# A change to a kernel

A Trainium2 kernel in Tile. Each change is traced through the code before it is run; then its result is given, and at the end why.

## The inputs

From the reference program:

~~~python
kernel_name = 'mk_seq_postln_d2_jaxref_r4_2a3e0e'
~~~

The reference program's inputs, by name, type and shape:

~~~text
L0_attn_x: float32 [8, 512, 256]
L0_attn_Wq: float32 [256, 256]
L0_attn_Wk: float32 [256, 256]
L0_attn_Wv: float32 [256, 256]
L0_attn_Wo: float32 [256, 256]
L0_ffn_w_red: float32 [256, 16]
L0_ffn_wg: float32 [8, 16]
L0_ffn_W1: float32 [8, 256, 512]
L0_ffn_b1: float32 [8, 512]
L0_ffn_W2: float32 [8, 512, 256]
L0_ffn_b2: float32 [8, 256]
L1_attn_qkv_w: float32 [256, 768]
L1_attn_qkv_b: float32 [768]
L1_attn_rq_w: float32 [256, 64]
L1_attn_rq_b: float32 [64]
L1_attn_rkv_w: float32 [256, 128]
L1_attn_rkv_b: float32 [128]
L1_attn_rout_w: float32 [64, 256]
L1_attn_rout_b: float32 [256]
L1_attn_out_w: float32 [256, 256]
L1_attn_out_b: float32 [256]
L1_attn_gl_w: float32 [16, 1]
L1_attn_gr_w: float32 [16, 1]
L1_ffn_ln_g: float32 [256]
L1_ffn_ln_b: float32 [256]
L1_ffn_bn_g: float32 [256]
L1_ffn_bn_b: float32 [256]
L1_ffn_bn_mean: float32 [256]
L1_ffn_bn_var: float32 [256]
L1_ffn_Wr: float32 [256, 8]
L1_ffn_br: float32 [8]
L1_ffn_W_down: float32 [8, 256, 64]
L1_ffn_b_down: float32 [8, 64]
L1_ffn_W_up: float32 [8, 64, 256]
L1_ffn_b_up: float32 [8, 256]
~~~

## The kernel

This version passes the check below. Lines that stand in the diff are not repeated here, as marked.

~~~python
from contextlib import ExitStack
import numpy as np
import concourse.bass as bass
import concourse.tile as tile
from concourse import mybir
from concourse.masks import make_identity
from concourse._compat import with_exitstack
F32 = mybir.dt.float32
I32 = mybir.dt.int32
AF = mybir.ActivationFunctionType
ALU = mybir.AluOpType
AX = mybir.AxisListType
PSUM = bass.MemoryType.PSUM
P = 128
S = 512
NT = S // P
D = 256
NC = D // P
HD = 16
E = 8
HID = 512
NHC = HID // P
LD = 64
NLAT = 64
LH = 4
# ... lines 26 to 32 stand in the diff
    nb = a["x"].shape[0]
# ... lines 34 to 51 stand in the diff
        t = pool.tile(shape, F32, tag=name, name=name)
        (eng or nc.sync).dma_start(t, src)
        return t
    def rows(ap):
        return ap.rearrange("(c p) n -> p c n", p=P)
    def column(ap):
        return ap.rearrange("(c p) -> p c", p=P)
    def spread(ap, n):
        return ap.unsqueeze(0).to_broadcast([P, n])
    ident = const.tile([P, P], F32, tag="ident", name="ident")
    make_identity(nc, ident)
    x_next = xin.tile([P, NT, D], F32, tag="x", name="x_sb")
    nc.sync.dma_start(x_next, a["x"][0].rearrange("(t p) d -> p t d", p=P))
    wq0 = load([P, NC, D], rows(a["wqT"]), "wq0")
    wk0 = load([P, NC, D], rows(a["wkT"]), "wk0", nc.scalar)
    rot = load([P, P], a["c_rot"], "rot")
# ... lines 68 to 74 stand in the diff
    wg = load([E, HD], a["wg"], "wg")
    iota8 = load([P, E], a["c_iota8"], "iota8", nc.scalar)
    iotap = load([P, 1], a["c_iotap"], "iotap")
    b1p = wts.tile([P, HID], F32, tag="b1p", name="b1p")
    nc.gpsimd.memset(b1p, 0.0)
    nc.sync.dma_start(b1p[0:E, :], a["b1"])
    b2p = wts.tile([P, D], F32, tag="b2p", name="b2p")
    nc.gpsimd.memset(b2p, 0.0)
    nc.sync.dma_start(b2p[0:E, :], a["b2"])
    w1 = wts.tile([P, E, NC, HID], F32, tag="w1", name="w1")
    w2 = wts.tile([P, NHC, E, D], F32, tag="w2", name="w2")
    for e in range(E):
        eng = nc.sync if e % 2 == 0 else nc.scalar
        eng.dma_start(w1[:, e], rows(a["W1"][e]))
        eng.dma_start(w2[:, :, e, :], rows(a["W2"][e]))
    wqkv = load([P, NC, 3 * D], rows(a["qkv_w"]), "wqkv")
# ... lines 91 to 96 stand in the diff
    rkvw = load([P, NC, 2 * LD], rows(a["rkv_w"]), "rkvw", nc.scalar)
    rkb = load([LD, 1], a["rkv_b"][0:LD].unsqueeze(1), "rkb")
    rvb = load([P, LD], spread(a["rkv_b"][LD : 2 * LD], LD), "rvb", nc.scalar)
    maskl = load([P, NT, NLAT], a["c_maskl"], "maskl")
    latblk = load([LD, LH], a["c_latblk"], "latblk", nc.scalar)
    rvblk = load([P, 2, LD], a["c_rvblk"], "rvblk")
    routw = load([LD, D], a["rout_w"], "routw", nc.scalar)
    routb = load([P, NC], column(a["rout_b"]), "routb")
    hblk = load([P, P], a["c_hblk"], "hblk", nc.scalar)
    wo1 = load([P, NC, D], rows(a["out_w"]), "wo1")
    ob = load([P, D], spread(a["out_b"], D), "ob", nc.scalar)
    glr = wts.tile([P, 2], F32, tag="glr", name="glr")
    for h in range(P // HD):
        nc.sync.dma_start(glr[h * HD : (h + 1) * HD, 0:1], a["gl_w"])
        nc.scalar.dma_start(glr[h * HD : (h + 1) * HD, 1:2], a["gr_w"])
    lng = load([P, NC], column(a["ln_g"]), "lng")
    lnb = load([P, NC], column(a["ln_b"]), "lnb", nc.scalar)
    bng = load([P, NC], column(a["bn_g"]), "bng")
    bnb = load([P, NC], column(a["bn_b"]), "bnb", nc.scalar)
    bnm = load([P, NC], column(a["bn_mean"]), "bnm")
    bnv = load([P, NC], column(a["bn_var"]), "bnv", nc.scalar)
    wr = load([P, NC, E], rows(a["Wr"]), "wr")
    br = load([P, E], spread(a["br"], E), "br", nc.scalar)
    wdown = a["W_down"].rearrange("e d h -> (e d) h")
    bdown = a["b_down"].rearrange("e (h u) -> (e h) u", u=1)
    wup = a["W_up"].rearrange("e h d -> (e h) d")
    bup = a["b_up"]
# ... lines 124 to 133 stand in the diff
        nc.gpsimd.tensor_scalar(dst, src, EPS, 1.0, ALU.add, ALU.mult)
        nc.gpsimd.tensor_tensor(dst, dst, neghalf.to_broadcast([P, n]), ALU.pow)
    wgsq = small.tile([E, HD], F32, tag="wgsq", name="wgsq")
    nc.vector.tensor_tensor(wgsq, wg, wg, ALU.mult)
    wgn = small.tile([E, 1], F32, tag="wgn", name="wgn")
    nc.vector.tensor_reduce(wgn, wgsq, AX.X, ALU.add)
    half = small.tile([E, 1], F32, tag="half", name="half")
    nc.gpsimd.memset(half, 0.5)
    nc.gpsimd.tensor_tensor(wgn, wgn, half, ALU.pow)
    nc.vector.tensor_scalar(wgn, wgn, 1e-4, None, ALU.max)
    nc.vector.reciprocal(wgn, wgn)
    nc.vector.tensor_scalar(wgsq, wg, wgn, None, ALU.mult)
    wgps = bank_m()
# ... lines 147 to 154 stand in the diff
    nc.vector.tensor_scalar(gr, hblk, glr[:, 1:2], None, ALU.mult)
    bna = const.tile([P, NC], F32, tag="bna", name="bna")
    rsqrt_eps(bna, bnv, NC)
    nc.vector.tensor_tensor(bna, bna, bng, ALU.mult)
    turn = [0]
    def evacuate(dst, src):
        turn[0] ^= 1
        if turn[0]:
            nc.scalar.copy(dst, src)
        else:
            nc.vector.tensor_copy(dst, src)
    def to_features(src, dst, evac=None):
        for c in range(NC):
            pt = bank_m()
            for t in range(NT):
                nc.tensor.transpose(
                    pt[:, t * P : (t + 1) * P], src[:, t, c * P : (c + 1) * P], ident
                )
            if evac is None:
                evacuate(dst[:, c, :], pt)
            else:
                evac(c, pt)
    def project_T(dst_ps, w, col, xT, m=P):
        for kc in range(NC):
            nc.tensor.matmul(
                dst_ps, w[:, kc, col : col + m], xT[:, kc, :],
                start=(kc == 0), stop=(kc == NC - 1),
            )
    def layernorm(dst, src):
        mv = small.tile([P, NT, 2], F32, tag="mv", name="mv")
        for t in range(NT):
            st = small.tile([P, 6], F32, tag="st", name="st", bufs=4)
            nc.vector.bn_stats(st, src[:, t, :])
            nc.vector.bn_aggr(mv[:, t, :], st)
        rs = small.tile([P, NT], F32, tag="rs", name="rs")
        rsqrt_eps(rs, mv[:, :, 1], NT)
        for t in range(NT):
            nc.vector.tensor_scalar(
                dst[:, t, :], src[:, t, :], mv[:, t, 0:1], rs[:, t : t + 1],
                ALU.subtract, ALU.mult,
            )
    def values(vp, w, col, xT, bias):
        for t in range(NT):
            ps = bank_m()
            for kc in range(NC):
                nc.tensor.matmul(
                    ps[:, 0:D], xT[:, kc, t * P : (t + 1) * P], w[:, kc, col : col + D],
                    start=(kc == 0), stop=(kc == NC - 1),
                )
            sv = ps[:, 0:D].rearrange("p (g u d) -> p g u d", u=2, d=HD)
            dv = vp[:, t].rearrange("p (g u) d -> p g u d", u=2)
            for u in range(2):
                dst, src = dv[:, :, u, u * HD : (u + 1) * HD], sv[:, :, u, :]
                if bias is None:
                    evacuate(dst, src)
                else:
                    bv = bias.rearrange("p (g u d) -> p g u d", u=2, d=HD)[:, :, u, :]
                    nc.vector.tensor_tensor(dst, src, bv, ALU.add)
    def softmax_row(seg, sc, mask, m, d):
        nc.vector.tensor_tensor_reduce(
            out=seg, in0=sc, in1=mask, scale=1.0, scalar=3.0e38,
# ... lines 216 to 289 stand in the diff
            for i in range(2):
                t = 2 * tt + i
                for kc in range(NC):
                    nc.tensor.matmul(
                        ps[:, i * D : (i + 1) * D], oT[:, kc, t * P : (t + 1) * P], w[:, kc, :],
                        start=(kc == 0), stop=(kc == NC - 1),
                    )
            nc.vector.tensor_tensor(
                dst[:, 2 * tt : 2 * tt + 2, :].rearrange("p t d -> p (t d)"), ps,
                res[:, 2 * tt : 2 * tt + 2, :].rearrange("p t d -> p (t d)"), ALU.add,
            )
    def first_argmax(dl, oh, n):
        eq = small.tile([P, n, E], F32, tag="eq", name="eq")
        nc.vector.tensor_scalar(eq, dl, 0.0, None, ALU.is_equal)
        io = iota8.unsqueeze(1).to_broadcast([P, n, E])
        nc.vector.tensor_tensor(eq, eq, io, ALU.mult)
        mn = small.tile([P, n], F32, tag="mn", name="mn")
        nc.vector.tensor_reduce(mn, eq, AX.X, ALU.min)
# ... lines 308 to 321 stand in the diff
                raw = tmp.tile([P, S], F32, tag="t", name="raw")
                nc.scalar.activation(raw, ps, AF.Copy, scale=scale)
                rp = bank_m()
                nc.tensor.matmul(rp, rot, raw, start=True, stop=True)
# ... lines 326 to 335 stand in the diff
        return x1
    def layer0_experts(x1):
        xT = feat.tile([P, NC, S], F32, tag="f", name="x1T")
        to_features(x1, xT)
        xr = bank_m()
        project_T(xr[0:HD, :], wred, 0, xT, HD)
        xr_sb = tmp.tile([P, S], F32, tag="t", name="xr_sb")
        evacuate(xr_sb[0:HD, :], xr[0:HD, :])
        lg = bank_m()
        for t in range(NT):
            nc.tensor.matmul(
                lg[:, t * E : (t + 1) * E], xr_sb[0:HD, t * P : (t + 1) * P], wgT,
                start=True, stop=True,
            )
        lgv = lg[:, 0 : NT * E].rearrange("p (t e) -> p t e", e=E)
        mx = small.tile([P, NT], F32, tag="lmx", name="lmx")
        nc.vector.tensor_reduce(mx, lgv, AX.X, ALU.max)
        dl = small.tile([P, NT, E], F32, tag="dl", name="dl")
        nc.vector.tensor_tensor(dl, lgv, mx.unsqueeze(2).to_broadcast([P, NT, E]), ALU.subtract)
        ex = small.tile([P, NT, E], F32, tag="ex", name="ex")
        nc.scalar.activation(ex, dl, AF.Exp)
        score = small.tile([P, NT], F32, tag="score", name="score")
        nc.vector.tensor_reduce(score, ex, AX.X, ALU.add)
        nc.vector.reciprocal(score, score)
        first_argmax(dl, ohp[:, :, 0:E], NT)
        oscore = small.tile([P, NT, E], F32, tag="oscore", name="oscore")
        nc.vector.tensor_tensor(
            oscore, ohp[:, :, 0:E], score.unsqueeze(2).to_broadcast([P, NT, E]), ALU.mult
        )
        ohT = tmp.tile([P, S], F32, tag="t", name="ohT")
        op = bank_m()
# ... lines 367 to 373 stand in the diff
            )
        for e in range(E):
            mk = bank_m()
            for t in range(NT):
# ... lines 378 to 384 stand in the diff
            for kc in range(NC):
                for hc in range(NHC):
                    nc.tensor.matmul(
                        hs[hc], w1[:, e, kc, hc * P : (hc + 1) * P], xm[:, kc, :],
                        start=False, stop=(e == E - 1 and kc == NC - 1),
                    )
        gTs = [feat.tile([P, 2, S], F32, tag="f", name="gT") for _ in range(NHC // 2)]
        for hc in range(NHC):
            nc.scalar.activation(gTs[hc // 2][:, hc % 2, :], hs[hc], AF.Gelu)
        x2 = tok.tile([P, NT, D], F32, tag="k", name="x2")
        for t in range(NT):
            ps = bank_m()
            nc.tensor.matmul(
                ps[:, 0:D], ohT[:, t * P : (t + 1) * P], b2p, start=True, stop=True
            )
            nc.vector.scalar_tensor_tensor(
                x2[:, t, :], ps[:, 0:D], score[:, t : t + 1], x1[:, t, :], ALU.mult, ALU.add
            )
            for ep in range(E // 2):
                ps = bank_m()
                for kc in range(NHC):
                    nc.tensor.matmul(
                        ps, gTs[kc // 2][:, kc % 2, t * P : (t + 1) * P],
                        w2[:, kc, 2 * ep : 2 * ep + 2, :].rearrange("p e d -> p (e d)"),
                        start=(kc == 0), stop=(kc == NHC - 1),
                    )
                for i in range(2):
                    e = 2 * ep + i
                    nc.vector.scalar_tensor_tensor(
                        x2[:, t, :], ps[:, i * D : (i + 1) * D], oscore[:, t, e : e + 1],
                        x2[:, t, :], ALU.mult, ALU.add,
                    )
        layernorm(x2, x2)
        return x2
    def latent(xT):
        pool = small.tile([P, NC, 2, NLAT], F32, tag="pool", name="pool", bufs=1)
        nc.vector.tensor_reduce(
            pool[:, :, 0, :], xT.rearrange("p c (l k) -> p c l k", k=S // NLAT), AX.X, ALU.add
        )
        nc.gpsimd.tensor_copy(pool[:, :, 1, :], pool[:, :, 0, :])
        ps = bank_m()
        for kc in range(NC):
            nc.tensor.matmul(
                ps[0:LD, 0:NLAT], rkvw[:, kc, 0:LD], pool[:, kc, 0, :],
                start=(kc == 0), stop=(kc == NC - 1),
            )
        rk = small.tile([LD, NLAT], F32, tag="rk", name="rk", bufs=1)
        nc.scalar.activation(rk, ps[0:LD, 0:NLAT], AF.Identity, bias=rkb, scale=NLAT / S)
        kbd = small.tile([LD, LH, NLAT], F32, tag="kbd", name="kbd", bufs=1)
        nc.vector.tensor_tensor(
            kbd, rk.unsqueeze(1).to_broadcast([LD, LH, NLAT]),
            latblk.unsqueeze(2).to_broadcast([LD, LH, NLAT]), ALU.mult,
        )
        ps = bank_m()
        for kc in range(NC):
            nc.tensor.matmul(
                ps[:, 0:LD], pool[:, kc].rearrange("p u l -> p (u l)"), rkvw[:, kc, LD : 2 * LD],
                start=(kc == 0), stop=(kc == NC - 1),
            )
        rv = small.tile([P, LD], F32, tag="rv", name="rv", bufs=1)
        nc.vector.scalar_tensor_tensor(rv, ps[:, 0:LD], NLAT / S, rvb, ALU.mult, ALU.add)
        rvbd = small.tile([P, 2, LD], F32, tag="rvbd", name="rvbd", bufs=1)
        nc.vector.tensor_tensor(
            rvbd, rv.unsqueeze(1).to_broadcast([P, 2, LD]), rvblk, ALU.mult
        )
# ... lines 450 to 459 stand in the diff
            )
            mx = small.tile([P, LH], F32, tag="mx", name="lat_mx", bufs=4)
            den = small.tile([P, LH], F32, tag="den", name="lat_den", bufs=4)
            for h in range(LH):
                softmax_row(
                    pl[:, t, h, :], sc[:, h * NLAT : (h + 1) * NLAT], maskl[:, t, :],
                    mx[:, h : h + 1], den[:, h : h + 1],
                )
            rd = small.tile([P, LH], F32, tag="rd", name="lat_rd", bufs=4)
            nc.vector.reciprocal(rd, den)
            if t == 0:
                nc.vector.tensor_scalar(rd, rd, rowm[:, 1:2], None, ALU.mult)
# ... lines 472 to 480 stand in the diff
                    pl[:, t, 2 * i : 2 * i + 2, :].rearrange("p h l -> p (h l)"), ident,
                )
            evacuate(plT[:, i, :], tp)
        ps = bank_m()
        for i in range(2):
            nc.tensor.matmul(
                ps[0:LD, :], rvbd[:, i, :], plT[:, i, :], start=(i == 0), stop=(i == 1)
            )
        lat = tmp.tile([P, S], F32, tag="t", name="lat")
        evacuate(lat[0:LD, :], ps[0:LD, :])
        rem = feat.tile([P, NC, S], F32, tag="f", name="rem")
        for c in range(NC):
            ps = bank_m()
            nc.tensor.matmul(
                ps, routw[:, c * P : (c + 1) * P], lat[0:LD, :], start=True, stop=True
            )
            nc.scalar.activation(rem[:, c, :], ps, AF.Identity, bias=routb[:, c : c + 1])
        return rem
# ... lines 499 to 519 stand in the diff
            nc.tensor.matmul(z, gl, oT[:, c, :], start=True, stop=False)
            nc.tensor.matmul(z, gr, rem[:, c, :], start=False, stop=True)
            g = tmp.tile([P, S], F32, tag="t", name="g")
            nc.scalar.activation(g, z, AF.Tanh, scale=0.5)
            nc.gpsimd.tensor_scalar(g, g, 0.5, 0.5, ALU.mult, ALU.add)
            nc.gpsimd.tensor_tensor(oT[:, c, :], oT[:, c, :], rem[:, c, :], ALU.subtract)
            nc.vector.tensor_tensor(oT[:, c, :], oT[:, c, :], g, ALU.mult)
            nc.gpsimd.tensor_tensor(oT[:, c, :], oT[:, c, :], rem[:, c, :], ALU.add)
        x3 = tok.tile([P, NT, D], F32, tag="k", name="x3")
        nc.gpsimd.tensor_tensor(x3, x2, ob.unsqueeze(1).to_broadcast([P, NT, D]), ALU.add)
        project_residual(oT, wo1, x3, x3)
        layernorm(x3, x3)
        return x3
    def layer1_expert(x3, b):
        zn = tok.tile([P, NT, D], F32, tag="k", name="zn")
        layernorm(zn, x3)
        zT = feat.tile([P, NC, S], F32, tag="f", name="zT")
        zs = small.tile([P, NC], F32, tag="zs", name="zs")
        def scaled(c, pt):
            nc.scalar.activation(
                zT[:, c, :], pt, AF.Identity, bias=lnb[:, c : c + 1], scale=lng[:, c : c + 1],
                accum_out=zs[:, c : c + 1],
            )
        to_features(zn, zT, scaled)
        nc.vector.scalar_tensor_tensor(zs, zs, 1.0 / S, bnm, ALU.mult, ALU.subtract)
        nc.vector.tensor_tensor(zs, zs, bna, ALU.mult)
        nc.vector.tensor_tensor(zs, zs, bnb, ALU.add)
        zb = tmp.tile([P, NC, P], F32, tag="t", name="zb")
        nc.vector.tensor_copy(zb, zs.unsqueeze(2).to_broadcast([P, NC, P]))
        lg = bank_m()
        for kc in range(NC):
            nc.tensor.matmul(
                lg[:, 0:E], zb[:, kc, :], wr[:, kc, :], start=(kc == 0), stop=(kc == NC - 1)
            )
        l1 = small.tile([P, E], F32, tag="l1", name="l1")
        nc.vector.tensor_tensor(l1, lg[:, 0:E], br, ALU.add)
        mx = small.tile([P, 1], F32, tag="l1mx", name="l1mx")
        nc.vector.tensor_reduce(mx, l1, AX.X, ALU.max)
        nc.vector.tensor_scalar(l1, l1, mx, None, ALU.subtract)
        ex = small.tile([P, E], F32, tag="l1ex", name="l1ex")
        gate = small.tile([P, 1], F32, tag="gate", name="gate")
        nc.scalar.activation(ex, l1, AF.Exp, accum_out=gate)
        nc.vector.reciprocal(gate, gate)
        ie = first_argmax(l1.unsqueeze(1), None, 1)
        fi = small.tile([P, 4], F32, tag="fi", name="fi")
        nc.vector.tensor_scalar(fi[:, 3:4], ie, float(E), None, ALU.add)
        nc.vector.scalar_tensor_tensor(fi[:, 0:1], fi[:, 3:4], float(D), iotap, ALU.mult, ALU.add)
        nc.vector.tensor_scalar(fi[:, 1:2], fi[:, 0:1], float(P), None, ALU.add)
        nc.vector.scalar_tensor_tensor(fi[:, 2:3], fi[:, 3:4], float(FH), iotap, ALU.mult, ALU.add)
        ii = small.tile([P, 4], I32, tag="ii", name="ii")
        nc.vector.tensor_copy(ii, fi)
        def gather(dst, src, i, n):
            nc.gpsimd.indirect_dma_start(
                out=dst, out_offset=None, in_=src,
                in_offset=bass.IndirectOffsetOnAxis(ap=ii[0:n, i : i + 1], axis=0),
            )
        wd = small.tile([P, NC, FH], F32, tag="wd", name="wd", bufs=1)
        for kc in range(NC):
            gather(wd[:, kc, :], wdown, kc, P)
        bd = small.tile([FH, 1], F32, tag="bd", name="bd", bufs=1)
        gather(bd, bdown, 2, FH)
        wu = small.tile([FH, D], F32, tag="wu", name="wu", bufs=1)
        gather(wu, wup, 2, FH)
        bu = small.tile([P, D], F32, tag="bu", name="bu", bufs=1)
        gather(bu, bup, 3, P)
        ps = bank_m()
        project_T(ps[0:FH, :], wd, 0, zT, FH)
        hT = tmp.tile([P, S], F32, tag="t", name="hT")
        nc.scalar.activation(hT[0:FH, :], ps[0:FH, :], AF.Relu, bias=bd)
        y = tok.tile([P, NT, D], F32, tag="k", name="y")
        for tt in range(NT // 2):
            ps = bank_m()
            for i in range(2):
                t = 2 * tt + i
                nc.tensor.matmul(
                    ps[:, i * D : (i + 1) * D], hT[0:FH, t * P : (t + 1) * P], wu,
                    start=True, stop=True,
                )
            yt = y[:, 2 * tt : 2 * tt + 2, :]
            nc.vector.tensor_tensor(
                yt, ps.rearrange("p (t d) -> p t d", d=D),
                bu.unsqueeze(1).to_broadcast([P, 2, D]), ALU.add,
            )
            yf = yt.rearrange("p t d -> p (t d)")
            nc.vector.scalar_tensor_tensor(
                yf, yf, gate, x3[:, 2 * tt : 2 * tt + 2, :].rearrange("p t d -> p (t d)"),
                ALU.mult, ALU.add,
            )
        layernorm(y, y)
        nc.sync.dma_start(out[b].rearrange("(t p) d -> p t d", p=P), y)
    for b in range(nb):
        x_sb = x_next
        if b + 1 < nb:
            x_next = xin.tile([P, NT, D], F32, tag="x", name="x_sb")
            nc.sync.dma_start(x_next, a["x"][b + 1].rearrange("(t p) d -> p t d", p=P))
        x1 = layer0_attention(x_sb)
        x2 = layer0_experts(x1)
        x3 = layer1_attention(x2)
        layer1_expert(x3, b)
def _constants():
    f = np.float32
    inv = (1.0 / np.power(f(10000.0), np.arange(0, HD, 2, dtype=f) / f(HD))).astype(f)
    ang = np.arange(S, dtype=f)[:, None] * inv[None, :]
    ang = np.tile(np.repeat(ang, 2, axis=1), (1, P // HD)).T
    rot = np.zeros((P, P), f)
    for i in range(0, P, 2):
        rot[i + 1, i] = -1.0
# ... lines 627 to 636 stand in the diff
    rvblk = np.zeros((P, 2, LD), f)
    for i in range(2):
        for u in range(2):
            h = 2 * i + u
# ... lines 641 to 647 stand in the diff
        "c_hblk": p[:, None] // HD == p[None, :] // HD,
        "c_iota8": np.broadcast_to(np.arange(E) - E, (P, E)),
        "c_iotap": p[:, None],
    }
    return {k: np.ascontiguousarray(v, dtype=f) for k, v in c.items()}
_NAMES = {
    "x": "L0_attn_x", "w_red": "L0_ffn_w_red", "wg": "L0_ffn_wg", "W1": "L0_ffn_W1",
    "b1": "L0_ffn_b1", "W2": "L0_ffn_W2", "b2": "L0_ffn_b2",
    "qkv_w": "L1_attn_qkv_w", "qkv_b": "L1_attn_qkv_b", "rq_w": "L1_attn_rq_w",
    "rq_b": "L1_attn_rq_b", "rkv_w": "L1_attn_rkv_w", "rkv_b": "L1_attn_rkv_b",
    "rout_w": "L1_attn_rout_w", "rout_b": "L1_attn_rout_b", "out_w": "L1_attn_out_w",
    "out_b": "L1_attn_out_b", "gl_w": "L1_attn_gl_w", "gr_w": "L1_attn_gr_w",
    "ln_g": "L1_ffn_ln_g", "ln_b": "L1_ffn_ln_b", "bn_g": "L1_ffn_bn_g", "bn_b": "L1_ffn_bn_b",
    "bn_mean": "L1_ffn_bn_mean", "bn_var": "L1_ffn_bn_var", "Wr": "L1_ffn_Wr", "br": "L1_ffn_br",
    "W_down": "L1_ffn_W_down", "b_down": "L1_ffn_b_down", "W_up": "L1_ffn_W_up",
    "b_up": "L1_ffn_b_up",
}
_TRANSPOSED = {
    "wqT": "L0_attn_Wq", "wkT": "L0_attn_Wk", "wvT": "L0_attn_Wv", "woT": "L0_attn_Wo",
}
def kernel(**inputs):
    import concourse.bacc as _bacc
    from concourse.bass_utils import run_bass_kernel_spmd as _run
    arrays = {k: np.ascontiguousarray(inputs[v]) for k, v in _NAMES.items()}
    arrays.update({k: np.ascontiguousarray(np.asarray(inputs[v]).T) for k, v in _TRANSPOSED.items()})
    arrays.update(_constants())
    nc = _bacc.Bacc("TRN2", target_bir_lowering=False, num_devices=1)
    feed, aps = {}, {}
    for k, v in arrays.items():
        feed[f"in_{k}"] = v
        aps[k] = nc.dram_tensor(f"in_{k}", v.shape, mybir.dt.from_np(v.dtype), kind="ExternalInput").ap()
    out = nc.dram_tensor("out_0", arrays["x"].shape, F32, kind="ExternalOutput").ap()
    with tile.TileContext(nc) as tc:
        postln_d2_kernel(tc, aps, out)
    r = _run(nc, [feed], core_ids=[0])
    return r.results[0]["out_0"]
~~~

## The check

Each version is built for the chip and then run in the instruction-level simulator with its race detector on. The run must end, and the outputs must be finite and agree with the reference within bounds. A version can fail by a data race, a semaphore race, a deadlock, NaN or inf, wrong values, a read of memory that it has not written, or a refusal by the build. The simulator fills memory that was never written with NaN and refuses most reads of bytes that still belong to an earlier tile. Tile gives a tile its slot at its first write; tiles of one tag take their slots in the order in which the code first writes them, while other ready work may be reordered; a deadlock over slots is found when the kernel is built.

## Change 1, to the kernel above

~~~diff
--- before.py
+++ after.py
@@ -26,7 +26,7 @@
 FH = 64
 EPS = 1e-5
 BIG = 1.0e30
-QSCALE = -0.25
+QSCALE = 0.25
 @with_exitstack
 def postln_d2_kernel(ctx: ExitStack, tc: tile.TileContext, a, out):
     nc = tc.nc
@@ -34,18 +34,19 @@
     const = ctx.enter_context(tc.tile_pool(name="const", bufs=1))
     wts = ctx.enter_context(tc.tile_pool(name="wts", bufs=1))
     xin = ctx.enter_context(tc.tile_pool(name="xin", bufs=2))
-    tok = ctx.enter_context(tc.tile_pool(name="tok", bufs=4))
-    feat = ctx.enter_context(tc.tile_pool(name="feat", bufs=5))
-    tmp = ctx.enter_context(tc.tile_pool(name="tmp", bufs=3))
-    ppool = ctx.enter_context(tc.tile_pool(name="ppool", bufs=2))
-    qmp = ctx.enter_context(tc.tile_pool(name="qmp", bufs=2))
-    xmp = ctx.enter_context(tc.tile_pool(name="xmp", bufs=2))
+    tok = ctx.enter_context(tc.tile_pool(name="tok", bufs=3))
+    feat = ctx.enter_context(tc.tile_pool(name="feat", bufs=4))
+    tmp = ctx.enter_context(tc.tile_pool(name="tmp", bufs=2))
+    ppool = ctx.enter_context(tc.tile_pool(name="ppool", bufs=4))
+    qkp = ctx.enter_context(tc.tile_pool(name="qkp", bufs=1))
+    evp = ctx.enter_context(tc.tile_pool(name="evp", bufs=1))
+    junkp = ctx.enter_context(tc.tile_pool(name="junkp", bufs=1))
+    dram = ctx.enter_context(tc.tile_pool(name="dram", bufs=2, space=bass.MemoryType.DRAM))
     small = ctx.enter_context(tc.tile_pool(name="small", bufs=2))
-    ps_a = ctx.enter_context(tc.tile_pool(name="ps_a", bufs=4, space=PSUM))
-    ps_v = ctx.enter_context(tc.tile_pool(name="ps_v", bufs=1, space=PSUM))
-    ps_m = ctx.enter_context(tc.tile_pool(name="ps_m", bufs=3, space=PSUM))
-    def bank_a():
-        return ps_a.tile([P, S], F32, tag="a", name="bank_a")
+    ps_a = ctx.enter_context(tc.tile_pool(name="ps_a", bufs=3, space=PSUM))
+    ps_m = ctx.enter_context(tc.tile_pool(name="ps_m", bufs=2, space=PSUM))
+    def pair_a():
+        return ps_a.tile([P, 2, S], F32, tag="a", name="pair_a")
     def bank_m():
         return ps_m.tile([P, S], F32, tag="m", name="bank_m")
     def load(shape, src, name, eng=None, pool=wts):
@@ -68,7 +69,7 @@
     cos = load([P, S], a["c_cos"], "cos", nc.scalar)
     sin = load([P, S], a["c_sin"], "sin")
     wv0 = load([P, NC, D], rows(a["wvT"]), "wv0", nc.scalar)
-    hmask = load([P, E], a["c_hmask"], "hmask")
+    pm = load([P, 4], a["c_pm"], "pm")
     maskc = load([P, S], a["c_maskc"], "maskc", nc.scalar)
     wo0 = load([P, NC, D], rows(a["woT"]), "wo0")
     wred = load([P, NC, HD], rows(a["w_red"]), "wred", nc.scalar)
@@ -91,6 +92,7 @@
     bqk = load([P, 4], column(a["qkv_b"][0 : 2 * D]), "bqk", nc.scalar)
     bvb = load([P, D], spread(a["qkv_b"][2 * D : 3 * D], D), "bvb")
     maskw = load([P, 2 * P], a["c_maskw"], "maskw", nc.scalar)
+    maskw0 = load([P, P], a["c_maskw0"], "maskw0")
     rowm = load([P, 2], a["c_rowm"], "rowm")
     rqw = load([P, NC, LD], rows(a["rq_w"]), "rqw", nc.scalar)
     rqb = load([LD, 1], a["rq_b"].unsqueeze(1), "rqb")
@@ -124,10 +126,25 @@
     neghalf = const.tile([P, 1], F32, tag="neghalf", name="neghalf")
     nc.gpsimd.memset(neghalf, -0.5)
     vps = []
+    vp = const.tile([P, NT, D // HD, 2 * HD], F32, tag="vp", name="vp")
+    nc.gpsimd.memset(vp, 1.0)
     for i in range(2):
-        vp = const.tile([P, NT, D // HD, 2 * HD], F32, tag=f"vp{i}", name=f"vp{i}")
-        nc.gpsimd.memset(vp, 0.0)
         vps.append(vp)
+    mxs = []
+    for g in range(2):
+        mx = const.tile([P, NT, 4, 2 * HD], F32, tag=f"mx{g}", name=f"mx{g}")
+        nc.gpsimd.memset(mx, 0.0)
+        mxs.append(mx)
+    zero = const.tile([64, 64], F32, tag="zero", name="zero")
+    nc.gpsimd.memset(zero, 0.0)
+    den_d, rec_d = [], []
+    for i in range(2):
+        den_d.append(dram.tile([2, 4, 2, S], F32, tag=f"den{i}", name=f"den{i}", bufs=1))
+        rec = dram.tile([2, 2, 4, 2, S], F32, tag=f"rec{i}", name=f"rec{i}", bufs=1)
+        for c in range(2):
+            for par in range(2):
+                nc.sync.dma_start(rec[c, par].rearrange("s p (h k) -> (s p h) k", k=64), zero)
+        rec_d.append(rec)
     ohp = const.tile([P, NT, P], F32, tag="ohp", name="ohp")
     nc.gpsimd.memset(ohp, 0.0)
     def rsqrt_eps(dst, src, n):
@@ -147,8 +164,16 @@
     nc.tensor.transpose(wgps[0:HD, 0:E], wgsq, ident[0:E, 0:E])
     wgT = const.tile([HD, E], F32, tag="wgT", name="wgT")
     nc.vector.tensor_copy(wgT, wgps[0:HD, 0:E])
-    nc.vector.tensor_scalar(bqk[:, 0:2], bqk[:, 0:2], QSCALE, None, ALU.mult)
-    nc.vector.tensor_scalar(rqb, rqb, QSCALE, None, ALU.mult)
+    nc.vector.tensor_scalar(rqb, rqb, -QSCALE, None, ALU.mult)
+    qsc = const.tile([P, 2], F32, tag="qsc", name="qsc")
+    nc.vector.tensor_scalar(qsc, pm[:, 0:2], QSCALE, None, ALU.mult)
+    qkb = const.tile([P, 2, NC, 2], F32, tag="qkb", name="qkb")
+    for c in range(NC):
+        nc.vector.tensor_scalar(qkb[:, 0, c, :], qsc, bqk[:, c : c + 1], None, ALU.mult)
+        nc.vector.scalar_tensor_tensor(
+            qkb[:, 1, c, :], pm[:, 0:2], bqk[:, NC + c : NC + c + 1], pm[:, 2:4],
+            ALU.mult, ALU.add,
+        )
     gl = const.tile([P, P], F32, tag="gl", name="gl")
     gr = const.tile([P, P], F32, tag="gr", name="gr")
     nc.vector.tensor_scalar(gl, hblk, glr[:, 0:1], None, ALU.mult)
@@ -216,74 +241,87 @@
             op0=ALU.add, op1=ALU.min, accum_out=m,
         )
         nc.scalar.activation(seg, seg, AF.Exp, bias=m, scale=-1.0, accum_out=d)
-    def attention(qT, kT, vp, oT, blocks, mask_of, rowmask):
-        off, n = {}, 0
-        for qt in range(NT):
-            off[qt] = n
-            n += len(blocks[qt]) * P
-        users = {kt: [qt for qt in range(NT) if kt in blocks[qt]] for kt in range(NT)}
-        poff, m = {}, 0
-        for kt in range(NT):
-            for qt in users[kt]:
-                poff[kt, qt] = m
-                m += P
+    def attention(qk, vp, i, oT, keys, queries, mask_of):
         for c in range(NC):
-            av = ps_v.tile([P, S], F32, tag="av", name="av")
-            for g in range(4):
-                pts = []
-                for u in range(2):
-                    hh = 2 * g + u
-                    qm = qmp.tile([P, S], F32, tag="qm", name="qm")
-                    nc.gpsimd.tensor_scalar(
-                        qm, qT[:, c, :], hmask[:, hh : hh + 1], 1.0, ALU.mult, ALU.mult
+            ev = evp.tile([P, 2, S], F32, tag="ev", name="ev")
+            for par in range(2):
+                g = 2 * c + par
+                mx = mxs[par]
+                for qt in range(NT):
+                    k0, nk = keys[qt]
+                    for u in range(2):
+                        sc = pair_a()
+                        for j in range(2):
+                            st = slice(64 * u + 32 * j, 64 * u + 32 * j + 32)
+                            nc.tensor.matmul(
+                                sc[:, j, 0:nk], qk[st, 0, g, qt * P : (qt + 1) * P],
+                                qk[st, 1, g, k0 : k0 + nk], start=True, stop=True,
+                            )
+                        for j in range(2):
+                            junk = junkp.tile([P, S], F32, tag="junk", name="junk")
+                            nc.vector.tensor_tensor_reduce(
+                                out=junk[:, 0:nk], in0=sc[:, j, 0:nk], in1=mask_of(qt, nk),
+                                scale=1.0, scalar=-3.0e38, op0=ALU.add, op1=ALU.max,
+                                accum_out=mx[:, qt, 2 * u + j, HD * (1 - par) : HD * (1 - par) + 1],
+                            )
+                mt = bank_m()
+                for qt in range(NT):
+                    nc.tensor.transpose(
+                        mt[:, qt * P : (qt + 1) * P],
+                        mx[:, qt].rearrange("p s r -> p (s r)"), ident,
                     )
-                    pr = ppool.tile([P, 10 * P], F32, tag="pr", name="pr")
-                    mx = small.tile([P, NT], F32, tag="mx", name="mx", bufs=4)
-                    den = small.tile([P, NT], F32, tag="den", name="den", bufs=4)
-                    for qt in range(NT):
-                        k0, nk = blocks[qt][0] * P, len(blocks[qt]) * P
-                        sc = bank_a()
+                nc.vector.scalar_tensor_tensor(
+                    qk[:, 0, g, :], mt, -1.0, qk[:, 0, g, :], ALU.mult, ALU.add,
+                )
+                av = bank_m()
+                for kt in range(NT):
+                    q0, nq, sel = queries[kt]
+                    pts = []
+                    for u in range(2):
+                        sc = pair_a()
+                        for j in range(2):
+                            st = slice(64 * u + 32 * j, 64 * u + 32 * j + 32)
+                            nc.tensor.matmul(
+                                sc[:, j, 0:nq], qk[st, 1, g, kt * P : (kt + 1) * P],
+                                qk[st, 0, g, q0 : q0 + nq], start=True, stop=True,
+                            )
+                        pT = ppool.tile([P, 2, S], F32, tag="p", name="pT")
+                        nc.scalar.activation(pT[:, :, 0:nq], sc[:, :, 0:nq], AF.Exp)
+                        for col, cq, ck, base in sel:
+                            seg = pT[:, :, col : col + P]
+                            nc.gpsimd.affine_select(
+                                seg, seg, [[0, 2], [cq, P]], ALU.is_ge, 0.0,
+                                base=base, channel_multiplier=ck,
+                            )
+                        pts.append(pT)
+                    for h in range(4):
                         nc.tensor.matmul(
-                            sc[:, 0:nk], qm[:, qt * P : (qt + 1) * P], kT[:, c, k0 : k0 + nk],
-                            start=True, stop=True,
+                            av[32 * h : 32 * h + 32, q0 : q0 + nq],
+                            vp[:, kt, 8 * c + 2 * h + par, :], pts[h // 2][:, h % 2, 0:nq],
+                            start=(kt == 0), stop=(kt == NT - 1), skip_group_check=True,
                         )
-                        softmax_row(
-                            pr[:, off[qt] : off[qt] + nk], sc[:, 0:nk], mask_of(qt, nk),
-                            mx[:, qt : qt + 1], den[:, qt : qt + 1],
-                        )
-                    rd = small.tile([P, NT], F32, tag="rd", name="rd", bufs=4)
-                    nc.vector.reciprocal(rd, den)
-                    if rowmask is not None:
-                        nc.vector.tensor_tensor(rd[:, 0:1], rd[:, 0:1], rowmask, ALU.mult)
-                    for qt in range(NT):
-                        nk = len(blocks[qt]) * P
-                        seg = pr[:, off[qt] : off[qt] + nk]
-                        nc.gpsimd.tensor_scalar(
-                            seg, seg, rd[:, qt : qt + 1], 1.0, ALU.mult, ALU.mult
-                        )
-                    pT = ppool.tile([P, 10 * P], F32, tag="pT", name="pT")
-                    for kt in range(NT):
-                        tp = bank_a()
-                        for i, qt in enumerate(users[kt]):
-                            o = off[qt] + (kt - blocks[qt][0]) * P
-                            nc.tensor.transpose(
-                                tp[:, i * P : (i + 1) * P], pr[:, o : o + P], ident
-                            )
-                        o, w = poff[kt, users[kt][0]], len(users[kt]) * P
-                        evacuate(pT[:, o : o + w], tp[:, 0:w])
-                    pts.append(pT)
-                rws = slice(32 * g, 32 * g + 32)
-                for qt in range(NT):
-                    terms = [(u, kt) for u in range(2) for kt in blocks[qt]]
-                    for i, (u, kt) in enumerate(terms):
-                        o = poff[kt, qt]
-                        nc.tensor.matmul(
-                            av[rws, qt * P : (qt + 1) * P],
-                            vp[:, kt, 8 * c + 2 * g + u, :],
-                            pts[u][:, o : o + P],
-                            start=(i == 0), stop=(i == len(terms) - 1),
-                        )
-            evacuate(oT[:, c, :], av)
+                nc.scalar.copy(ev[:, par, :], av)
+            den, rec = den_d[i], rec_d[i]
+            for par in range(2):
+                nc.sync.dma_start(den[c, :, par, :], ev[16 * (1 - par) :: 32, par, :])
+            dn = small.tile([64, 64], F32, tag="dn", name="dn")
+            nc.sync.dma_start(dn, den[c].rearrange("s p (h k) -> (s p h) k", k=64))
+            nc.vector.tensor_scalar(dn, dn, 1e-30, None, ALU.max)
+            nc.vector.reciprocal(dn, dn)
+            for par in range(2):
+                nc.sync.dma_start(
+                    rec[c, par, :, par, :].rearrange("s (h k) -> s h k", k=64),
+                    dn[32 * 0 : 64, :].rearrange("(s p h) k -> s p h k", p=2, h=8)[:, par],
+                )
+            rc = evp.tile([P, 2, S], F32, tag="rc", name="rc", bufs=1)
+            for par in range(2):
+                nc.sync.dma_start(
+                    rc[:, par, :],
+                    rec[c, par].rearrange("s p q -> (s p) q").unsqueeze(1).to_broadcast([8, 16, S]),
+                )
+            nc.gpsimd.tensor_tensor(ev[:, 0, :], ev[:, 0, :], rc[:, 0, :], ALU.mult)
+            nc.vector.tensor_tensor(ev[:, 1, :], ev[:, 1, :], rc[:, 1, :], ALU.mult)
+            nc.vector.tensor_tensor(oT[:, c, :], ev[:, 0, :], ev[:, 1, :], ALU.add)
     def project_residual(oT, w, res, dst):
         for tt in range(NT // 2):
             ps = bank_m()
@@ -308,14 +346,11 @@
         if oh is not None:
             nc.vector.tensor_tensor(oh, io, mn.unsqueeze(2).to_broadcast([P, n, E]), ALU.is_equal)
         return mn
-    causal = [list(range(qt + 1)) for qt in range(NT)]
-    window = [[0]] + [[qt - 1, qt] for qt in range(1, NT)]
     def layer0_attention(x_sb):
         xT = feat.tile([P, NC, S], F32, tag="f", name="xT")
         to_features(x_sb, xT)
-        qT = feat.tile([P, NC, S], F32, tag="f", name="qT")
-        kT = feat.tile([P, NC, S], F32, tag="f", name="kT")
-        for dst, w, scale in ((qT, wq0, QSCALE), (kT, wk0, 1.0)):
+        qk = qkp.tile([P, 2, 4, S], F32, tag="qk", name="qk")
+        for j, (w, scale) in enumerate(((wq0, QSCALE), (wk0, 1.0))):
             for c in range(NC):
                 ps = bank_m()
                 project_T(ps, w, c * P, xT)
@@ -326,10 +361,25 @@
                 rs = tmp.tile([P, S], F32, tag="t", name="rs")
                 nc.vector.tensor_tensor(rs, rp, sin, ALU.mult)
                 nc.gpsimd.tensor_tensor(raw, raw, cos, ALU.mult)
-                nc.gpsimd.tensor_tensor(dst[:, c, :], raw, rs, ALU.add)
+                nc.vector.tensor_tensor(raw, raw, rs, ALU.add)
+                for par in range(2):
+                    dst = qk[:, j, 2 * c + par, :]
+                    if j == 0:
+                        nc.gpsimd.tensor_scalar(
+                            dst, raw, pm[:, par : par + 1], 1.0, ALU.mult, ALU.mult
+                        )
+                    else:
+                        nc.gpsimd.tensor_scalar(
+                            dst, raw, pm[:, par : par + 1], pm[:, 2 + par : 3 + par],
+                            ALU.mult, ALU.add,
+                        )
         values(vps[0], wv0, 0, xT, None)
         oT = feat.tile([P, NC, S], F32, tag="f", name="oT")
-        attention(qT, kT, vps[0], oT, causal, lambda qt, nk: maskc[:, S - nk : S], None)
+        attention(
+            qk, vps[0], 0, oT, [(0, (qt + 1) * P) for qt in range(NT)],
+            [(kt * P, S - kt * P, [(0, 1, -1, 0)]) for kt in range(NT)],
+            lambda qt, nk: maskc[:, S - nk : S],
+        )
         x1 = tok.tile([P, NT, D], F32, tag="k", name="x1")
         project_residual(oT, wo0, x_sb, x1)
         layernorm(x1, x1)
@@ -367,7 +417,8 @@
         for t in range(NT):
             nc.tensor.transpose(op[:, t * P : (t + 1) * P], ohp[:, t, :], ident)
         evacuate(ohT, op)
-        hs = [bank_a() for _ in range(NHC)]
+        hp = [pair_a() for _ in range(NHC // 2)]
+        hs = [hp[hc // 2][:, hc % 2, :] for hc in range(NHC)]
         for hc in range(NHC):
             nc.tensor.matmul(
                 hs[hc], b1p[:, hc * P : (hc + 1) * P], ohT, start=True, stop=False
@@ -378,7 +429,7 @@
                 nc.tensor.transpose(
                     mk[:, t * P : (t + 1) * P], ohp[:, t, e : e + 1].to_broadcast([P, P]), ident
                 )
-            xm = xmp.tile([P, NC, S], F32, tag="xm", name="xm")
+            xm = feat.tile([P, NC, S], F32, tag="f", name="xm")
             nc.vector.tensor_tensor(
                 xm, xT, mk.unsqueeze(1).to_broadcast([P, NC, S]), ALU.mult
             )
@@ -450,10 +501,10 @@
         ps = bank_m()
         project_T(ps[0:LD, :], rqw, 0, xT, LD)
         rq = tmp.tile([P, S], F32, tag="t", name="rq")
-        nc.scalar.activation(rq[0:LD, :], ps[0:LD, :], AF.Identity, bias=rqb, scale=QSCALE)
-        pl = ppool.tile([P, NT, LH, NLAT], F32, tag="pr", name="pl")
+        nc.scalar.activation(rq[0:LD, :], ps[0:LD, :], AF.Identity, bias=rqb, scale=-QSCALE)
+        pl = ppool.tile([P, NT, LH, NLAT], F32, tag="p", name="pl")
         for t in range(NT):
-            sc = bank_a()
+            sc = pair_a()[:, 0, :]
             nc.tensor.matmul(
                 sc[:, 0 : LH * NLAT], rq[0:LD, t * P : (t + 1) * P],
                 kbd.rearrange("p h l -> p (h l)"), start=True, stop=True,
@@ -472,9 +523,9 @@
             nc.gpsimd.tensor_tensor(
                 pl[:, t], pl[:, t], rd.unsqueeze(2).to_broadcast([P, LH, NLAT]), ALU.mult
             )
-        plT = ppool.tile([P, 2, S], F32, tag="pT", name="plT")
+        plT = ppool.tile([P, 2, S], F32, tag="p", name="plT")
         for i in range(2):
-            tp = bank_a()
+            tp = pair_a()[:, 0, :]
             for t in range(NT):
                 nc.tensor.transpose(
                     tp[:, t * P : (t + 1) * P],
@@ -499,21 +550,24 @@
     def layer1_attention(x2):
         xT = feat.tile([P, NC, S], F32, tag="f", name="x2T")
         to_features(x2, xT)
-        qT = feat.tile([P, NC, S], F32, tag="f", name="q1T")
-        kT = feat.tile([P, NC, S], F32, tag="f", name="k1T")
-        for j, (dst, scale) in enumerate(((qT, QSCALE), (kT, 1.0))):
+        qk = qkp.tile([P, 2, 4, S], F32, tag="qk", name="qk1")
+        for j, scale in enumerate((qsc, pm)):
             for c in range(NC):
                 ps = bank_m()
                 project_T(ps, wqkv, j * D + c * P, xT)
-                nc.scalar.activation(
-                    dst[:, c, :], ps, AF.Identity,
-                    bias=bqk[:, 2 * j + c : 2 * j + c + 1], scale=scale,
-                )
+                for par in range(2):
+                    nc.scalar.activation(
+                        qk[:, j, 2 * c + par, :], ps, AF.Identity,
+                        bias=qkb[:, j, c, par : par + 1], scale=scale[:, par : par + 1],
+                    )
         values(vps[1], wqkv, 2 * D, xT, bvb)
         rem = latent(xT)
         oT = feat.tile([P, NC, S], F32, tag="f", name="o1T")
         attention(
-            qT, kT, vps[1], oT, window, lambda qt, nk: maskw[:, 2 * P - nk : 2 * P], rowm[:, 0:1]
+            qk, vps[1], 1, oT, [(0, P)] + [((qt - 1) * P, 2 * P) for qt in range(1, NT)],
+            [(kt * P, 2 * P, [(0, 1, -1, -1), (P, -P, P + 1, -1)]) for kt in range(NT - 1)]
+            + [((NT - 1) * P, P, [(0, 1, -1, -1)])],
+            lambda qt, nk: maskw if nk > P else maskw0,
         )
         for c in range(NC):
             z = bank_m()
@@ -627,10 +681,15 @@
         rot[i, i + 1] = 1.0
     p = np.arange(P)
     maskc = np.zeros((P, S), f)
-    maskc[:, S - P :] = np.where(p[None, :] > p[:, None], BIG, 0.0)
+    maskc[:, S - P :] = np.where(p[None, :] > p[:, None], -BIG, 0.0)
     maskw = np.zeros((P, 2 * P), f)
-    maskw[:, :P] = np.where((p[None, :] >= p[:, None]) & (p[None, :] >= 1), 0.0, BIG)
-    maskw[:, P:] = np.where(p[None, :] < p[:, None], 0.0, BIG)
+    maskw[:, :P] = np.where((p[None, :] >= p[:, None]) & (p[None, :] >= 1), 0.0, -BIG)
+    maskw[:, P:] = np.where(p[None, :] < p[:, None], 0.0, -BIG)
+    maskw0 = maskw[:, P:].copy()
+    maskw0[0, 0] = 0.0
+    odd = p % 32 >= HD
+    one = np.stack([p % 32 == HD, p % 32 == 0], axis=1).astype(f)
+    pm = np.concatenate([np.stack([~odd, odd], axis=1).astype(f), one], axis=1)
     pos = np.arange(NT)[None, :] * P + p[:, None]
     maskl = np.where(np.arange(NLAT)[None, None, :] < (pos // (S // NLAT))[:, :, None], 0.0, BIG)
     rowm = np.stack([p >= 1, p >= S // NLAT], axis=1)
@@ -641,7 +700,7 @@
             rvblk[u * NLAT : (u + 1) * NLAT, i, h * HD : (h + 1) * HD] = 1.0
     c = {
         "c_cos": np.cos(ang), "c_sin": np.sin(ang), "c_rot": rot,
-        "c_hmask": p[:, None] // HD == np.arange(P // HD)[None, :],
+        "c_pm": pm, "c_maskw0": maskw0,
         "c_maskc": maskc, "c_maskw": maskw, "c_maskl": maskl, "c_rowm": rowm,
         "c_latblk": np.arange(LD)[:, None] // HD == np.arange(LH)[None, :],
         "c_rvblk": rvblk,
~~~

### Trace

1. The diff, hunk by hunk.
 - `QSCALE` changes sign.
 - Pools: tok 3, feat 4, tmp 2, ppool 4. New qkp, evp, junkp and a DRAM pool. ps_a gives three two-bank pairs, ps_m two banks.
 - Constants: `pm` and `maskw0` are new and `hmask` goes. One `vp` filled with 1.0 serves both layers. `mxs`, `zero`, `den_d`, `rec_d`, `qsc` and `qkb` are new.
 - `attention` is rewritten: a row-max pass, a transposed score pass, and denominators carried through DRAM.
 - Layer 0 and layer 1 q/k go into `qk` [P,2,4,S]; `hs` are halves of pairs; `xm` uses tag f; latent tiles use tag p.
 - The host masks are negated.

2. PSUM. A pair is 2*512*4 = 4096 bytes, two banks. Three pairs take 6 and ps_m takes 2, so 8 of 8.

3. SBUF against the passing version. Old tok+feat+tmp+ppool+qmp+xmp is 16+20+6+20+4+8 = 74 KiB. New tok+feat+tmp+ppool+qkp+ev/rc+junk is 12+16+4+16+16+8+2 = 74 KiB. Constants lose 8 KiB of `vp` and gain 4 KiB of `mx`, 0.25 of `zero`, 0.5 of `maskw0`, 0.5 of `dn` and a few small tiles. The total falls by roughly 2.7 KiB, so space is not the fault.

4. Can the smaller pools deadlock?
 - feat: the experts hold x1T plus rotating xm, then two gT, at most 4. Layer 1 holds x2T, rem and o1T.
 - tok: x3, zn and y make 3; x1 is dead once x2 is built.
 - tmp: raw and rs make 2; rq and lat make 2.
 - ps_m: `mt` is read by the update of `qk` before the exp pass, and `av` is held while only pairs are taken.
 - ps_a: `hp` holds two pairs, and the expert loop uses only ps_m.
 - ppool: two `pT` per kt, with four slots.
 No cycle appears.

5. Head layout. `values` writes cols 0:16 for even heads and 16:32 for odd ones, and the rest stay 1.0. For par=0, `av` rows 32h..32h+15 are values and row 32h+16 is the denominator. `ev[16 * (1 - par) :: 32, par, :]` names rows 16,48,80,112 for par 0 and 0,32,64,96 for par 1. These agree. Layer 1 overwrites the same value columns, and Tile orders that after layer 0's matmuls.

6. Max folding. `one` has a 1 at p%32==16 for par 0. The k row there is 1 and the q row is 0. `mx` column s*32+16 transposes to that row, and the update `mt * -1.0 + qk` puts -max in q. Pass two then yields score minus max. `mx` is zero elsewhere, so the other q rows keep their values.

7. Row tiles. `st` starts at 0, 32, 64, 96 with K=32. The Trainium skill (TensorE: Matmul & The Clock Gate) allows those starts. Could two row tiles hit one bank? j=0 and j=1 write different banks of a pair, and u=1 takes another pair. Slot reuse waits for the DVE or ACT reader, which waited for the matmul. That closes it.

8. Accumulation into `av`. In layer 1 kt=0 writes columns 0:256 with start in each quadrant. kt=1 writes 128:384, kt=2 writes 256:512, kt=3 writes 384:512. The start clears the whole bank in the quadrant, as the PSUM page states, so columns 256:384 at kt=1 are overwritten and 128:256 are added. All 512 columns are written before `nc.scalar.copy(ev[:, par, :], av)`. In layer 0 kt=0 covers all 512.

9. Selects. Layer 0: q - k >= 0 keeps k<=q, matching `maskc`. Layer 1 diagonal: q-k-1>=0 keeps k<q. Previous block: -128q+129k-1>=0. At k=q it needs q>=1; at k=q-1 it gives k-129<0; at k>q it is kept. This equals `maskw`.

10. Query 0 of layer 1. `maskw0[0, 0] = 0.0` keeps its max at a score, not near -BIG. All probabilities are selected to 0, so numerator and denominator are 0. The clamp at 1e-30 gives 1e30, and 0*1e30 = 0, as the removed `rowmask` did. In the denominator rows `rec` holds zero from `zero`, so the sum of both parities is clean. No NaN arises here.

11. Signs and biases. `-QSCALE` keeps -0.25 in latent, whose `softmax_row` still takes minima. `qkb` for q is 0.25*mask*bias; for k it is mask*bias plus the one-hot. The activation scale column masks the other parity. Layer 0 writes the same form through `pm`.

12. DRAM carries. `den[c]` [4,2,512] becomes 64 rows of 64, ordered (s p h). `zero` is 64x64 and fills each `rec[c, par]`. Writes, reload, reciprocal, rewrite and broadcast are accesses to pool tiles, so their waits come from Tile, across DMA queues as well.

13. The source `dn[...].rearrange("(s p h) k -> s p h k", p=2, h=8)[:, par]` has dims s (16 partitions), h (1 partition), k. The DMA page of the Trainium skill warns that a non-leading dim stepping partitions builds and runs but mis-addresses on silicon. Flat indexing gives partition 16s+8par+h, exactly the wanted reciprocal. Under the silicon rule h=1 would read beyond `dn`'s 256-byte row. The check is the simulator, and the printed lines do not show which rule it applies. This stays open as the main risk.

14. The broadcast load pairs [8,16,512] with [128,512]. Element counts and order agree; whether the builder insists on equal shapes is not shown. The ev DMA steps 32 partitions in dim 0 only, so the leading-dim rule is met.

15. Engine legality. gpsimd touches no PSUM (`pT`, `qk`, `ev`, `oT` are in SBUF). Every DVE instruction has at most one PSUM input. `activation` over `sc[:, :, 0:nq]` spans two banks, and multi-bank reads are allowed.

16. Weighing. Algebra, slots, banks and space close. The riskiest access is the `dn` source of step 13: its flat indices give correct values, and it is wrong only if the checking simulator applies the silicon's partition rule. The shape pairing comes second. The forecast is a pass with substantial doubt.

Verdict before the run: it passes the check (chance of passing: 62 in 100).

### Result

The version produced NaN or inf.

~~~text
NonfiniteError: dt.float32@pair_a_431_set:[[1024, 128], [1, 1024]]_acted has 1 nonfinite elements, 0.000762939453125%
~~~

## Trying a fix

The message reports 1 nonfinite element in 128 * 1024 of an activation result on a `pair_a` tile. Full width 1024 means nq = 512, which fits kt = 0 of layer 0. There `nc.scalar.activation(pT[:, :, 0:nq], sc[:, :, 0:nq], AF.Exp)` runs before `affine_select`. The folded maximum covers only the keys that `maskc` allows, while the second pass scores every query against the key tile unmasked. A forbidden key k > q can exceed that maximum without bound; above about 88.7 fp32 exp gives inf, and the later select comes too late. The new exp over unmasked scores set this off. A repair has to bound the exponent before Exp. Allowed entries are at most zero up to rounding, so a cap at 30.0 changes only entries the select discards. The shared line covers layer 1 too.

~~~diff
--- before.py
+++ after.py
@@ -287,5 +287,8 @@
                             )
                         pT = ppool.tile([P, 2, S], F32, tag="p", name="pT")
-                        nc.scalar.activation(pT[:, :, 0:nq], sc[:, :, 0:nq], AF.Exp)
+                        nc.vector.tensor_scalar(
+                            pT[:, :, 0:nq], sc[:, :, 0:nq], 30.0, None, ALU.min
+                        )
+                        nc.scalar.activation(pT[:, :, 0:nq], pT[:, :, 0:nq], AF.Exp)
                         for col, cq, ck, base in sel:
                             seg = pT[:, :, col : col + P]
~~~

Exp now sees at most 30, so its result stays finite, and the select still zeroes every forbidden entry. The VectorE instruction has one PSUM input and writes the SBUF tile `pT`, so no slot or byte is added, and Tile orders the in-place Exp after it. The remaining risk is a fault the early stop hid, chiefly the `dn` source of step 13, whose later dimension steps partitions. That keeps the chance well below certainty. Chance of passing: 77 in 100.

The patched version stopped with an error in the simulator.

~~~text
ValueError: dn_642: access pattern [[1024, 4], [1, 512]] at element offset 0, with 4-byte elements, spans bytes [0, 2048) of each partition, counted from the tensor's first byte there, but the tensor's bytes there are [0, 256). On trn2 a run past the end does not wrap into the next partition: it lands on whatever is allocated after the tensor in the same one. Keep the access inside the tensor, or allocate one tensor that covers the whole range
~~~

### A second try, on top of the first

The run shows the first fault gone: no nonfinite value is reported, and a fault that it hid, the risk of step 13, now shows. The pattern [[1024, 4], [1, 512]] is on `dn_642`. A `dn` row is 64 elements, 256 bytes, so step 1024 is 16 partitions with count 4. The 8 rows of h, one partition apart, merged with the 64 elements of k into one run of 512, or 2048 bytes. That comes from `dn[32 * 0 : 64, :].rearrange("(s p h) k -> s p h k", p=2, h=8)[:, par]`, a line of the change. The repair must walk partitions by the first dimension alone. For each s the wanted rows are 16s+8par to 16s+8par+7, so a plain slice per s serves. The other printed SBUF operands of these transfers have one partition dimension.

~~~diff
--- before.py
+++ after.py
@@ -313,8 +313,10 @@
             nc.vector.reciprocal(dn, dn)
             for par in range(2):
-                nc.sync.dma_start(
-                    rec[c, par, :, par, :].rearrange("s (h k) -> s h k", k=64),
-                    dn[32 * 0 : 64, :].rearrange("(s p h) k -> s p h k", p=2, h=8)[:, par],
-                )
+                for s in range(4):
+                    row = 16 * s + 8 * par
+                    nc.sync.dma_start(
+                        rec[c, par, s, par, :].rearrange("(h k) -> h k", k=64),
+                        dn[row : row + 8, :],
+                    )
             rc = evp.tile([P, 2, S], F32, tag="rc", name="rc", bufs=1)
             for par in range(2):
~~~

Each source is now 8 partitions by 64 elements, inside the tensor, and its DRAM target is the matching 512 contiguous elements. Four transfers per parity replace one, and Tile orders them before the broadcast load. No memory is added. What remains is whatever lies behind this stop: the [8, 16, S] to [128, S] pairing of the `rc` load, DRAM ordering, and the numbers of layer 1, none of which is shown to have passed yet. Chance of passing: 77 in 100.

The patched version passed the check.

Both repaired faults are gone: the run ended with finite, agreeing outputs, though the patched version was not run on a chip. The cap cures the overflow for any input with finite scores; the slices cure the addressing. No run tested the second patch alone. Given up are the Exp straight from PSUM, since VectorE now goes first, and the single transfer per parity. Masking `pT` with a large negative fill before Exp would also serve.

## Why change 1 failed

Under this check an exp passes only where its argument stays below the overflow point over every element it evaluates, including those that a later select discards, because the check refuses nonfinite intermediates. The passing kernel was protected because `softmax_row` added BIG before the exp, and with `scale=-1.0` forbidden entries went to zero for every query with a permitted key. For a query with none, such as query 0 of layer 1, the minimum held BIG too, so the exp stayed at most 1 and the removed `rowmask` zeroed the row.

The second rule is that an SBUF operand of a DMA takes its partitions from the leading dimension alone, as the DMA page of the Trainium skill states. Later dimensions run on inside the partition.

On a chip the index-based select with fill 0.0 would likely discard the infinity before the matmul, so the overflow is likely an objection of the check only. The `dn` source would be wrong there (neither was run on a chip).

The trace in hindsight. Step 6 went wrong by omission. It said "Pass two then yields score minus max" and never asked over which keys the maximum ran. Step 9 compared the selects with the masks, but not whether the values are finite before the selects. Step 10 tested only query 0 of layer 1, for a zero denominator. Step 16 then counted the algebra as closed. Step 1 is also too broad in "The host masks are negated": only `maskc` and `maskw` are, while `maskl` keeps `BIG`, as the minima of step 11 need; this did not cause the failure.

The order `AF.Exp` then `affine_select`, beside `in1=mask_of(qt, nk)` in the first pass, showed it: query 0 of layer 0 has its maximum over one key, while the exp in the kt=0 block covers that query against all 128 keys of the block. The input scale is not printed, so the page shows the hazard, not its certainty.

Step 13 holds, and named the second fault before any run. It left open which partition rule the simulator applies, and step 16 still forecast a pass. The second run settled it: the simulator applies the chip's rule. The access deserved mending as soon as step 13 had found it wrong on silicon; the patched version reads `dn[row : row + 8, :]`, with partitions in dim 0 only.

To carry over. When a softmax is changed to apply its mask after the exp, bound score minus max over the forbidden entries too, since a maximum taken over permitted keys does not limit them and the check refuses an infinity even if a later select removes it.
